# A change to a kernel

A Trainium2 kernel in raw Bass. Each change is traced through the code before it is run; then its result is given, and at the end why.

## The inputs

From the reference program:

~~~python
kernel_name = 'mk_flamingo_gated_d2_seqx_r8_4b49d9'
~~~

The reference program's inputs, by name, type and shape:

~~~text
x: float32 [8, 128, 128]
ctx_1024: float32 [8, 128, 128]
g_xattn: float32 [2]
g_ffn: float32 [2]
L0_xattn_wq: float32 [128, 128]
L0_xattn_bq: float32 [128]
L0_xattn_wk: float32 [128, 128]
L0_xattn_bk: float32 [128]
L0_xattn_wv: float32 [128, 128]
L0_xattn_bv: float32 [128]
L0_xattn_wo: float32 [128, 128]
L0_xattn_bo: float32 [128]
L0_ffn_Wg: float32 [16, 128]
L0_ffn_W1: float32 [16, 128, 128]
L0_ffn_b1: float32 [16, 128]
L0_ffn_W2: float32 [16, 128, 128]
L0_ffn_b2: float32 [16, 128]
L0_ffn_W3: float32 [16, 128, 128]
L0_ffn_b3: float32 [16, 128]
L1_xattn_Wq: float32 [128, 128]
L1_xattn_bq: float32 [128]
L1_xattn_Wk: float32 [128, 128]
L1_xattn_bk: float32 [128]
L1_xattn_Wv: float32 [128, 128]
L1_xattn_bv: float32 [128]
L1_ffn_weight: float32 [128, 128]
L1_ffn_aux_weight1: float32 [128, 128]
L1_ffn_aux_weight2: float32 [128, 128]
L1_ffn_bias: float32 [128]
~~~

## The kernel

This version passes the check below. Parts that the changes do not touch are left out, as marked.

~~~python
import numpy as np
import concourse.bass as bass
from concourse import mybir
from contextlib import ExitStack
F32 = mybir.dt.float32
F32R = mybir.dt.float32r
BF16 = mybir.dt.bfloat16
F16 = mybir.dt.float16
U32 = mybir.dt.uint32
ALU = mybir.AluOpType
ACT = mybir.ActivationFunctionType
AX = mybir.AxisListType.X
P = 128
D = 128
B = 8
HALVES = 2
HB = B // HALVES
HT = HB * P
T = B * P
H = 16
HD = D // H
E = 16
G = 4
EG = E // G
EPS = 1e-5
ROUTE_SCALE = 2.5
BIG = 3.0e38
TAKEN = 3.3e38
A_WK, A_WQ, A_ID, A_COL = 0, D, 2 * D, 3 * D
A_W = 3 * D + 4
(W_V, W_O, W_Q1, W_K1, W_F, W_A1, W_A2, W_G, W_LOW) = (0, 256, 384, 512, 640, 768, 896, 1024, 1024 + E)
B_W = W_LOW + G * G
Q_PARTS = (0, 0, 0, 1, 1, 2)
K_PARTS = (0, 1, 2, 0, 1, 0)
MAX_ROW = HD * len(Q_PARTS)
TWO_ONES = 0x3F803F80
GROUPS = 4
GH = H // GROUPS
NG = B * GROUPS
ST_LAG = 9
AV_LAG = ST_LAG + 3
VC = 3 * HD + 1
RING = 4
SETS = (range(0, HB), range(HB, HB + 2), range(HB + 2, B))
STEPS = NG + AV_LAG + GROUPS
EARLY = 2
CHUNKS = ((0, 2), (2, 5), (5, 10), (10, 16))
STEP_EXP = 42
STEP_N2 = 32
HRING = 4
WEB = 4
AHEAD = 2
def flamingo(nc, x, ctx_t, w_a, w_b, rows, gates, b2, w_big, b_cols, out):
    scale0 = float(HD) ** -0.5
    scale1 = float(D) ** -0.5
    web_dram = nc.dram_tensor("web_dram", [E, T], F32, kind="Internal").ap()
    stack = ExitStack()
    with stack:
        def sb(name, shape, dt=F32):
            return stack.enter_context(nc.sbuf_tensor(name, shape, dt))
        def sem(name):
            return stack.enter_context(nc.semaphore(name))
        def set_seqs(k):
            return slice(SETS[k].start, SETS[k].stop)
        def set_tok(k):
            return slice(SETS[k].start * P, SETS[k].stop * P)
        def set_cols(k):
            return slice(0, len(SETS[k]) * P)
        def norm_range(norm, k):
            return seqs_range(k) if norm <= 2 else SETS[k]
        def flat(ap):
            return ap.rearrange("p b t -> p (b t)")
        x0 = sb("x0", [P, B, D])
        x1 = sb("x1", [P, B, D])
        x2 = x0
        x3 = x1
        xn = sb("xn", [P, B, D])
        xn_t = sb("xn_t", [P, T])
        xh = sb("xh", [P, T], F32R)
        xl = sb("xl", [P, T], F32R)
        ctx_sb = sb("ctx_sb", [P, T])
        wa = sb("wa", [P, A_W])
        wb = sb("wb", [P, B_W])
        row_sb = sb("row_sb", [P, 4 * D])
        ones_row = sb("ones_row", [1, P])
        gate_sb = sb("gate_sb", [P, 4])
        tg = sb("tg", [P, 4])
        b2_sb = sb("b2_sb", [E, D])
        b2_twice = sb("b2_twice", [E, D])
        wh = sb("wh", [P, E, 3 * D], F32R)
# ... lines 91 to 125 left out
        with ExitStack() as first:
            def once(name, shape, dt=F32):
                return first.enter_context(nc.sbuf_tensor(name, shape, dt))
            pe = once("pe", [P, RING, GH * P])
            pe_free = flat(pe[:, :, :]).bitcast(BF16)
            parts = [once(f"parts{n}", [P, 3, HT], BF16) for n in range(2)]
            parts += [pe_free[:, n * 3 * HT:(n + 1) * 3 * HT].rearrange("p (s t) -> p s t", s=3) for n in range(2)]
            p1 = once("p1", [P, RING, GH * P], F16)
            p2 = once("p2", [P, RING, GH * P], F16)
        hh = sb("hh", [P, HRING, HT], F32R)
        hl = sb("hl", [P, HRING, HT], F32R)
        qs_free = qs[:, :, :].rearrange("p h t -> p (h t)").bitcast(F32)
        a1, th, uu, h0 = (qs_free[:, n * T:(n + 1) * T].rearrange("p (s t) -> p s t", s=2) for n in range(4))
        web, hw = (qs_free[:, n * T:(n + 2) * T].rearrange("p (s t) -> p s t", s=4) for n in (4, 6))
        ks_free = ks[:, :, :].rearrange("p h t -> p (h t)").bitcast(F32)
        y_t, q1_t, pr, pr_t, fft, x4 = (ks_free[:, n * T:(n + 1) * T] for n in range(6))
        pr, pr_t, fft, x4 = (t.rearrange("p (b t) -> p b t", b=B) for t in (pr, pr_t, fft, x4))
        w_first = ctx_sb[:, 0:EARLY * 3 * D].rearrange("p (e w) -> p e w", e=EARLY)
        w_rest = ks_free[:, 0:(E - EARLY) * 3 * D].rearrange("p (e w) -> p e w", e=E - EARLY)
        negm1 = sb("negm1", [P, 2, B])
        den1 = sb("den1", [P, 2, B])
        ps = stack.enter_context(nc.psum_tensor("ps", [P, 8, 512], F32))
        ident = wa[:, A_ID:A_ID + P]
        x_in, ctx_in = ([sem(f"{n}_in{h}") for h in range(HALVES)] for n in ("x", "ctx"))
        wa_in, wb_in, row_in, gate_in, b2_in, bcol_in = (
            sem(n) for n in ("wa_in", "wb_in", "row_in", "gate_in", "b2_in", "bcol_in"))
        rows_in = [sem(f"rows_in{n}") for n in range(4)]
        negm_in = [sem(f"negm_in{n}") for n in range(2)]
        web_in = [sem(f"web_in{n}") for n in range(WEB)]
        raw_in = [sem(f"raw_in{n}") for n in range(len(CHUNKS))]
        wt_out = sem("wt_out")
        out_done = sem("out_done")
# ... lines 158 to 164 left out
        v_proj, v_evac, v_bias, v_part1, v_rest, v_part2, v_done = (
            sem(n) for n in ("v_proj", "v_evac", "v_bias", "v_part1", "v_rest", "v_part2", "v_done"))
        k1_proj, k1_evac, wf_mm, wf_evac, tg_ready, identb_ready, xb_ready, bcol_ready = (
            sem(n) for n in ("k1_proj", "k1_evac", "wf_mm", "wf_evac", "tg_ready", "identb_ready", "xb_ready",
                             "bcol_ready"))
        s_ready, max_done, negm_ready, t_ready, t_evac = (
            sem(n) for n in ("s_ready", "max_done", "negm_ready", "t_ready", "t_evac"))
        st_ready, exp_done, p2_pool, p2_vec, av_done = (
            sem(n) for n in ("st_ready", "exp_done", "p2_pool", "p2_vec", "av_done"))
        o_done, o_proj, x1_done = (sem(n) for n in ("o_done", "o_proj", "x1_done"))
        x_split, gate_mm, gate_evac, gate_exp, wts_ready, wts_tr, wt_evac, b2_ready, b2_mm, low_done = (
            sem(n) for n in ("x_split", "gate_mm", "gate_evac", "gate_exp", "wts_ready", "wts_tr", "wt_evac",
                             "b2_ready", "b2_mm", "low_done"))
# ... lines 178 to 184 left out
        def wait(eng, s, count):
            if not isinstance(count, int) or count > 0:
                eng.wait_ge(s, count)
        def tok(b):
            return slice(b * P, (b + 1) * P)
        def half(h):
            return slice(h * HT, (h + 1) * HT)
        def seqs(h):
            return slice(h * HB, (h + 1) * HB)
        def seqs_range(h):
            return range(h * HB, (h + 1) * HB)
        def w_of(e):
            if isinstance(e, int) and e < EARLY:
                return w_first[:, e:e + 1, :]
            return w_rest[:, bass.ds(e - EARLY, 1), :]
        def by_vec(j):
            return j % GROUPS == GROUPS - 1
        def wait_p2(eng, j):
            if j >= 0:
                if by_vec(j):
                    eng.wait_ge(p2_vec, j // GROUPS + 1)
                else:
                    eng.wait_ge(p2_pool, j - j // GROUPS + 1)
        def t_before_negm(b):
            return b + max(0, b - 3)
        def t_before_o(b):
            return min(B, b + 4) + b
        NORMS = [(1, 0), (1, 1), (2, 0), (2, 1), (3, 0), (4, 0), (3, 1), (3, 2), (4, 1), (4, 2)]
        def norm_count(norm, h):
            return NORMS.index((norm, h)) + 1
        def stage_bank(stage, k):
            n = ("experts", "norm 3", "queries", "scores", "probabilities", "values", "norm 4", "last").index(stage)
            return (6, 0, 2)[k] + n % 2
        def norm_bank(norm, h):
            return 4 + h if norm == 1 else (0, 6)[h] if norm == 2 else stage_bank(f"norm {norm}", h)
        def gate_bank(h):
            return (1, 7)[h]
        def wts_bank(h):
            return (0, 6)[h]
        block = stack.enter_context(nc.Block())
        @block.sync
        def _(sp):
            x_t = x.rearrange("b t d -> t b d")
            sp.dma_start(x0[:, seqs(0), :], x_t[:, seqs(0), :]).then_inc(x_in[0], 16)
            sp.dma_start(wa[:, :], w_a).then_inc(wa_in, 16)
            sp.dma_start(x0[:, seqs(1), :], x_t[:, seqs(1), :]).then_inc(x_in[1], 16)
            for h in range(HALVES):
                sp.dma_start(ctx_sb[:, half(h)], ctx_t[:, half(h)]).then_inc(ctx_in[h], 16)
            sp.dma_start(wb[:, :], w_b).then_inc(wb_in, 16)
            sp.dma_start(row_sb[:, :], rows.partition_broadcast(P)).then_inc(row_in, 16)
            sp.dma_start(gate_sb[:, :], gates.partition_broadcast(P)).then_inc(gate_in, 16)
            for n in range(4):
                dst, terms = (qs, Q_PARTS) if n % 2 else (ks, K_PARTS)
                sp.wait_ge(pads, n + 1)
                for part, ready in enumerate((part1, part2, part3)):
                    sp.wait_ge(ready, n + 1)
                    for r, term in enumerate(terms):
                        if term == part:
                            sp.dma_start(dst[r * HD:(r + 1) * HD, :, half(n // 2)],
                                         parts[n][:, part, :]).then_inc(rows_in[n], 16)
            sp.dma_start(b2_sb[:, :], b2).then_inc(b2_in, 16)
            sp.dma_start(bcol[:, :, 1:3], b_cols).then_inc(bcol_in, 16)
            def bring_weights(c):
                lo, hi = CHUNKS[c]
                dst = w_first if c == 0 else w_rest[:, lo - EARLY:hi - EARLY, :]
                sp.dma_start(dst, w_big[:, lo:hi, :]).then_inc(raw_in[c], 16)
            sp.wait_ge(v_proj, 4)
            sp.wait_ge(k1_proj, 2)
            bring_weights(0)
            for b in range(B):
                sp.wait_ge(t_evac, t_before_negm(b) + 1)
                sp.dma_start(qs[MAX_ROW:MAX_ROW + 2, :, tok(b)], negm_rows[:, b % 2, :]).then_inc(negm_in[b % 2], 16)
            def store_weights(h):
                sp.wait_ge(wt_evac, h + 1)
                sp.dma_start(web_dram[:, half(h)], wt_t[:, half(h)]).then_inc(wt_out, 16)
                sp.wait_ge(wt_out, 16 * (h + 1))
            def spread(u, e, s, h):
                wait(sp, mult_done, u - (WEB - 1))
                sp.dma_start(web[:, s, :], web_dram[bass.ds(e, 1), half(h)].partition_broadcast(P))\
                    .then_inc(web_in[s], 16)
            sp.wait_ge(st_ready, NG)
            bring_weights(1)
            store_weights(0)
            for s in range(WEB):
                spread(s, s, s, 0)
            bring_weights(2)
            bring_weights(3)
            with sp.Fori(WEB, E - WEB + 1, WEB) as e:
                for s in range(WEB):
                    spread(e + s, e + s, s, 0)
            store_weights(1)
            with sp.Fori(0, E - WEB + 1, WEB) as e:
                for s in range(WEB):
                    spread(e + (E + s), e + s, s, 1)
            out_t = out.rearrange("b t d -> t b d")
            for k in range(len(SETS)):
                sp.wait_ge(x4_done, k + 1)
                sp.dma_start(out_t[:, set_seqs(k), :], x4[:, set_seqs(k), :]).then_inc(out_done, 16)
            sp.wait_ge(out_done, 16 * len(SETS))
        @block.gpsimd
        def _(pool):
            def root(norm, k):
                bs = norm_range(norm, k)
                pool.wait_ge(var_ready, norm_count(norm, k))
                pool.tensor_tensor(rstd[:, bs.start:bs.stop], var_eps[:, bs.start:bs.stop],
                                   minus_half[:, bs.start:bs.stop], ALU.pow).then_inc(rstd_ready, 1)
# ... lines 291 to 300 left out
            def add_bias(w, h):
                pool.wait_ge(v_evac, 2 * h + 2)
                v, bias = values[:, w, seqs(h), :], row_sb[:, (w + 1) * D:(w + 2) * D]
                pool.tensor_tensor(v, v, bias.unsqueeze(1).broadcast_to([P, HB, D]), ALU.add).then_inc(v_bias, 1)
            pool.wait_ge(row_in, 16)
            def values_rest(h):
                hv = slice(h * HB * H, (h + 1) * HB * H)
                vf = v0_flat[:, half(h)].rearrange("p (n d) -> p n d", d=HD)
                pool.wait_ge(v_part1, h + 1)
                pool.tensor_tensor(vf, vf, v_parts[:, hv, 2 * HD:3 * HD], ALU.subtract).then_inc(v_rest, 1)
            def values_third(h):
                hv = slice(h * HB * H, (h + 1) * HB * H)
                vf = v0_flat[:, half(h)].rearrange("p (n d) -> p n d", d=HD)
                pool.wait_ge(v_part2, h + 1)
                pool.tensor_tensor(v_parts[:, hv, 0:HD], vf, v_parts[:, hv, HD:2 * HD],
                                   ALU.subtract).then_inc(v_done, 1)
            def split13(e):
                pool.wait_ge(w_hi, e + 1)
                pool.tensor_tensor(wl[:, bass.ds(e, 1), 0:2 * D], w_of(e)[:, :, 0:2 * D],
                                   wh[:, bass.ds(e, 1), 0:2 * D].bitcast(F32), ALU.subtract).then_inc(w13_lo, 1)
# ... lines 321 to 324 left out
            for j in range(NG):
                if j == 5:
                    values_rest(1)
                if j == 7:
                    values_third(1)
                if j in (10, 13):
                    add_bias(1, (j - 10) // 3)
                if j == STEP_N2 - ST_LAG:
                    root(2, 0)
                if j in (NG - 6, NG - 2):
                    split13(0 if j == NG - 6 else 1)
                if not by_vec(j):
                    pool.wait_ge(exp_done, j + 1)
                    wait(pool, av_done, j - RING + 1)
                    pool.tensor_tensor(p2[:, j % RING, :], pe[:, j % RING, :], p1[:, j % RING, :],
                                       ALU.subtract).then_inc(p2_pool, 1)
            def weight(u, s, w):
                pool.wait_ge(web_in[w], (u - w) * (16 // WEB) + 16)
                pool.wait_ge(h0_done, u + 1)
                if not isinstance(u, int) or u >= HRING:
                    pool.wait_ge(lo_done[s], u - HRING + 2 - s)
                pool.tensor_tensor(hw[:, w, :], h0[:, s, :], web[:, w, :], ALU.mult).then_inc(mult_done, 1)
            def low_h(u, w):
                pool.wait_ge(hi_done, u + 1)
                pool.tensor_tensor(hl[:, w, :], hw[:, w, :], hh[:, w, :].bitcast(F32),
                                   ALU.subtract).then_inc(lo_done[1], 2)
            for u in range(2 * E):
                if EARLY <= u + AHEAD < E:
                    split13(u + AHEAD)
                if u >= 4 and u % 2 == 0:
                    low_h(u - 3, (u - 3) % HRING)
# ... lines 356 to 363 left out
        def _(act):
# ... lines 365 to 367 left out
            def first_part(n):
                col = A_COL + (1 - n % 2)
                act.wait_ge(proj_ready, n + 1)
                act.activation(parts[n][:, 0, :], ps[:, n, :], ACT.Identity, bias=wa[:, col:col + 1]).then_inc(part1, 1)
            def second_part(n):
                act.wait_ge(rest_ready, n + 1)
                act.activation(parts[n][:, 1, :], rest[:, n % 2, :], ACT.Copy).then_inc(part2, 1)
# ... lines 375 to 384 left out
            def values_out(n):
                act.wait_ge(v_proj, n + 1)
                act.activation(values[:, :, 2 * n:2 * n + 2, :],
                               ps[:, 6 + n % 2, :].rearrange("p (i w d) -> p w i d", i=2, w=2),
                               ACT.Copy).then_inc(v_evac, 1)
            def values_part(n, h):
                hv = slice(h * HB * H, (h + 1) * HB * H)
                act.wait_ge((v_bias, v_rest)[n], h + 1)
                act.activation(v_parts[:, hv, (2 - n) * HD:(3 - n) * HD],
                               v0_flat[:, half(h)].rearrange("p (n d) -> p n d", d=HD),
                               ACT.Copy).then_inc((v_part1, v_part2)[n], 1)
            values_out(0)
            values_out(1)
            for h in range(HALVES):
                act.wait_ge(k1_proj, h + 1)
                act.activation(k1_t[:, half(h)], ps[:, 4 + h, :], ACT.Identity,
                               bias=wa[:, A_COL + 3:A_COL + 4]).then_inc(k1_evac, 1)
            values_out(2)
            values_out(3)
            def norm_out(norm, k):
                bs = norm_range(norm, k)
                columns, src = slice(bs.start * P, bs.stop * P), ps[:, norm_bank(norm, k), 0:len(bs) * P]
                act.wait_ge(xn_tr, norm_count(norm, k))
                if norm == 2:
                    act.activation(xh[:, columns], src, ACT.Copy)
                act.activation(xn_t[:, columns], src, ACT.Copy).then_inc(xn_t_ready, 1)
            def gate_exponential(h):
                act.wait_ge(gate_evac, h + 1)
                act.activation(sg[:, seqs(h), :], raw[:, seqs(h), :], ACT.Exp, scale=-1.0).then_inc(gate_exp, 1)
            def high_w(e):
                if isinstance(e, int):
                    act.wait_ge(raw_in[[e < hi for lo, hi in CHUNKS].index(True)], 16)
                act.activation(wh[:, bass.ds(e, 1), :], w_of(e), ACT.Copy).then_inc(w_hi, 1)
            def high_h(u):
                w = u % HRING
                act.wait_ge(mult_done, u + 1)
                wait(act, w2_done, u - (HRING - 1))
                act.activation(hh[:, w, :], hw[:, w, :], ACT.Copy).then_inc(hi_done, 1)
            def first_product(u, e, s):
                act.wait_ge(a_ready, u + 1)
                wait(act, h0_done, u - 1)
                act.activation(a1[:, s, :], ps[:, s, :], ACT.Identity,
                               bias=bcol[:, bass.ds(e, 1), 1:2].rearrange("p e o -> p (e o)"))
                act.activation(th[:, s, :], ps[:, s, :], ACT.Tanh, scale=0.5,
                               bias=bcol[:, bass.ds(e, 1), 0:1].rearrange("p e o -> p (e o)")).then_inc(act_t, 1)
            for step in range(STEPS):
# ... lines 431 to 439 left out
                if step in (2, 3):
                    n = step - 2
                    act.wait_ge(wf_mm, n + 1)
                    act.activation(wf[:, n, :], ps[:, 7, 0:D], ACT.Copy).then_inc(wf_evac, 1)
                if step == 16:
                    act.wait_ge(bcol_in, 16)
                    act.activation(bcol[:, :, 0:1], bcol[:, :, 1:2], ACT.Copy, scale=0.5).then_inc(bcol_ready, 1)
                    act.wait_ge(b2_in, 16)
                    act.activation(b2_twice[:, :], b2_sb[:, :], ACT.Copy, scale=2.0).then_inc(b2_ready, 1)
                if step == STEP_N2 + 2:
                    norm_out(2, 0)
                if step == STEP_N2 + 4:
                    gate_exponential(0)
                if step in (STEP_EXP - 6, STEP_EXP - 4):
                    high_w(0 if step == STEP_EXP - 6 else 1)
                j = step - ST_LAG
                if j == 0:
                    act.wait_ge(rows_in[2], 16 * len(K_PARTS))
                    act.wait_ge(rows_in[3], 16 * len(Q_PARTS))
                if 0 <= j < NG:
                    act.wait_ge(st_ready, j + 1)
                    wait_p2(act, j - RING)
                    act.activation(pe[:, j % RING, :], ps[:, 2 + j % 2, :], ACT.Exp, scale=scale0)
                    wait(act, av_done, j - RING + 1)
# ... lines 464 to 470 left out
                        act.activation(negm_rows[:, b % 2, :], ps[0:2 * H, 6, 0:P // 2].bitcast(BF16),
                                       ACT.Copy).then_inc(t_evac, 1)
                    b = step // GROUPS - 4
                    if 0 <= b < B:
                        act.wait_ge(t_ready, t_before_o(b) + 1)
                        wait(act, o_proj, b - 1)
                        act.activation(o_t[:, b % 2, :], ps[:, 6, 0:P], ACT.Copy).then_inc(t_evac, 1)
                if step in (STEP_EXP + 1, STEP_EXP + 3):
                    u = (step - STEP_EXP - 1) // 2
                    high_w(u + AHEAD)
                    first_product(u, u, u)
            def y_out(k):
                h, first = divmod(SETS[k].start, HB)
                act.wait_ge(w2_done, E * (h + 1))
                act.activation(y_t[:, set_tok(k)], ps[:, 4 + h, first * P:(first + len(SETS[k])) * P],
                               ACT.Copy).then_inc(y_evac, 1)
            def queries(k):
                act.wait_ge(q1_mm, k + 1)
                act.activation(q1_t[:, set_tok(k)], ps[:, stage_bank("queries", k), set_cols(k)], ACT.Identity,
                               bias=wa[:, A_COL + 2:A_COL + 3]).then_inc(q1_evac, 1)
            def exponentials(k):
                act.wait_ge(negm1_done, k + 1)
                for i, b in enumerate(SETS[k]):
                    e = act.activation(pr[:, b, :], ps[:, stage_bank("scores", k), tok(i)], ACT.Exp, scale=scale1,
                                       bias=negm1[:, 1, b:b + 1], accum_out=den1[:, 0, b:b + 1])
                e.then_inc(p_done, 1)
            def last_tanh(k):
                act.wait_ge(f_mm, k + 1)
                act.activation(flat(fft[:, set_seqs(k), :]), ps[:, stage_bank("last", k), set_cols(k)],
                               ACT.Tanh).then_inc(f_tanh, 1)
            for u in range(EARLY, 2 * E):
                if u + AHEAD < E:
                    high_w(u + AHEAD)
                if u >= 3:
                    high_h(u - 3)
                first_product(u, u % E, u % 2)
                if u == 4:
                    norm_out(2, 1)
                if u == 7:
                    gate_exponential(1)
                if u == E + 3:
                    y_out(0)
                if u == E + 9:
                    norm_out(3, 0)
                if u == E + 11:
                    queries(0)
# ... lines 517 to 536 left out
        def _(pe_):
            def norm_turn(norm, k):
                pe_.wait_ge(xn_ready, norm_count(norm, k))
                turn_sequences(norm_range(norm, k), norm_bank(norm, k))
            def gate_scores(h):
                pe_.wait_ge(xn_t_ready, norm_count(2, h))
                for i in range(HB):
                    m = pe_.matmul(ps[:, gate_bank(h), i * E:(i + 1) * E], xn_t[:, tok(h * HB + i)],
                                   wb[:, W_G:W_G + E], start=True, stop=True)
                m.then_inc(gate_mm, 1)
            def turn_weights(h):
                pe_.wait_ge(wts_ready, h + 1)
                pe_.wait_ge(low_done, h + 1)
                for i in range(HB):
                    t = pe_.transpose(ps[0:E, wts_bank(h), tok(i)], wts[:, h * HB + i, :], ident)
                t.then_inc(wts_tr, 1)
            def turn_sequences(bs, bank):
                for i, b in enumerate(bs):
                    t = pe_.transpose(ps[:, bank, tok(i)], xn[:, b, :], ident)
                t.then_inc(xn_tr, 1)
# ... lines 557 to 566 left out
            def project_values(n):
                wait(pe_, v_evac, n - 1)
                for i in range(2):
                    m = pe_.matmul(ps[:, 6 + n % 2, i * 2 * D:(i + 1) * 2 * D], ctx_sb[:, tok(2 * n + i)],
                                   wb[:, W_V:W_V + 2 * D], start=True, stop=True)
                m.then_inc(v_proj, 1)
            pe_.wait_ge(wb_in, 16)
            project_values(0)
            project_values(1)
            for h in range(HALVES):
                pe_.matmul(ps[:, 4 + h, :], wb[:, W_K1:W_K1 + D], ctx_sb[:, half(h)], start=True,
                           stop=True).then_inc(k1_proj, 1)
            def up(u):
                h, e = divmod(u, E)
                wait(pe_, w13_lo, min(u, E - 1) + 1)
                for bank, col, freed, ready in ((u % 2, 0, act_t, a_ready), (2 + u % 2, D, h0_done, c_ready)):
                    wait(pe_, freed, u - 1)
                    cols = slice(col, col + D)
                    pe_.matmul(ps[:, bank, :], wh[:, e, cols], xh[:, half(h)], start=True, stop=False)
                    pe_.matmul(ps[:, bank, :], wh[:, e, cols], xl[:, half(h)], start=False, stop=False)
                    pe_.matmul(ps[:, bank, :], wl[:, e, cols], xh[:, half(h)], start=False,
                               stop=True).then_inc(ready, 1)
            for step in range(STEPS):
                if step in (1, 2):
                    project_values(step + 1)
                if step == 3:
                    pe_.wait_ge(v_evac, 4)
                    pe_.matmul(ps[:, 7, 0:D], wb[:, W_A1:W_A1 + D], wb[:, W_A2:W_A2 + D], start=True,
                               stop=True).then_inc(wf_mm, 1)
                if step == 4:
                    pe_.wait_ge(wf_evac, 1)
                    pe_.matmul(ps[:, 7, 0:D], wb[:, W_F:W_F + D], wf[:, 0, :], start=True, stop=True).then_inc(wf_mm, 1)
                if step == STEP_N2 + 2:
                    pe_.wait_ge(max_done, NG)
                    norm_turn(2, 0)
                if step == STEP_N2 + 3:
                    gate_scores(0)
                if step == STEP_N2 + 8:
                    turn_weights(0)
                j = step
                if j < NG:
                    b, g = divmod(j, GROUPS)
                    if j % (GROUPS * HB) == 0:
                        for n in (0, 1):
                            pe_.wait_ge(rows_in[2 * (b // HB) + n], 16 * len(Q_PARTS))
                    if j == 0:
                        pe_.wait_ge(rest_ready, 2)
# ... lines 614 to 619 left out
                if j == 0:
                    pe_.wait_ge(rest_ready, 4)
                if 0 <= j < NG:
                    b, g = divmod(j, GROUPS)
                    if g == 0:
# ... lines 625 to 631 left out
                if 0 <= j < NG:
# ... lines 633 to 637 left out
                    if g == 0:
                        wait(pe_, o_done, b - 1)
                    wait_p2(pe_, j)
                    for i in range(GH):
# ... lines 642 to 647 left out
                if step % GROUPS == 1:
# ... lines 649 to 658 left out
                    if 0 <= b < B:
                        pe_.wait_ge(o_done, b + 1)
                        wait(pe_, t_evac, t_before_o(b))
                        pe_.transpose(ps[:, 6, 0:P], o_nat[:, b % 2, :], ident).then_inc(t_ready, 1)
# ... lines 663 to 665 left out
                        pe_.wait_ge(t_evac, t_before_o(b) + 1)
                        if b == 0:
                            pe_.wait_ge(wf_evac, 2)
                        wait(pe_, x1_done, b)
                        pe_.matmul(ps[:, 7, 0:D], o_t[:, b % 2, :], wb[:, W_O:W_O + D], start=True,
                                   stop=True).then_inc(o_proj, 1)
                if step in (STEP_EXP, STEP_EXP + 2):
                    if step == STEP_EXP:
                        pe_.wait_ge(low_done, 1)
                        pe_.wait_ge(wt_evac, 1)
                        pe_.wait_ge(exp_done, NG)
                    up((step - STEP_EXP) // 2)
            def down(u):
                h, e = divmod(u, E)
                pe_.wait_ge(lo_done[u % 2], u + 2 - u % 2)
                wait(pe_, w2_lo, min(u, E - 1) + 1)
                y = ps[:, 4 + h, :]
                cols = slice(2 * D, 3 * D)
                pe_.matmul(y, wh[:, e, cols], hh[:, u % HRING, :], start=False, stop=False, skip_group_check=True)
                pe_.matmul(y, wh[:, e, cols], hl[:, u % HRING, :], start=False, stop=False, skip_group_check=True)
                pe_.matmul(y, wl[:, e, cols], hh[:, u % HRING, :], start=False, stop=True,
                           skip_group_check=True).then_inc(w2_done, 1)
            def open_sum(h):
                pe_.wait_ge(wt_evac, h + 1)
                pe_.matmul(ps[:, 4 + h, :], b2_twice[:, :], wt_t[:, half(h)], start=True, stop=True).then_inc(b2_mm, 1)
            def y_back(k):
                pe_.wait_ge(y_evac, k + 1)
                for i, b in enumerate(SETS[k]):
                    t = pe_.transpose(ps[:, stage_bank("experts", k), tok(i)], y_t[:, tok(b)], ident)
                t.then_inc(y_tr, 1)
            def queries(k):
                pe_.wait_ge(xn_t_ready, norm_count(3, k))
                pe_.matmul(ps[:, stage_bank("queries", k), set_cols(k)], wb[:, W_Q1:W_Q1 + D], xn_t[:, set_tok(k)],
                           start=True, stop=True).then_inc(q1_mm, 1)
            def scores(k):
                pe_.wait_ge(q1_evac, k + 1)
                for i, b in enumerate(SETS[k]):
                    m = pe_.matmul(ps[:, stage_bank("scores", k), tok(i)], q1_t[:, tok(b)], k1_t[:, tok(b)],
                                   start=True, stop=True)
                m.then_inc(s1_mm, 1)
            def turn_probabilities(k):
                pe_.wait_ge(p_done, k + 1)
                for i, b in enumerate(SETS[k]):
                    t = pe_.transpose(ps[:, stage_bank("probabilities", k), tok(i)], pr[:, b, :], ident)
                t.then_inc(p_tr, 1)
            def by_values(k):
                pe_.wait_ge(p_evac, k + 1)
                for i, b in enumerate(SETS[k]):
                    m = pe_.matmul(ps[:, stage_bank("values", k), tok(i)], pr_t[:, b, :], v1[:, b, :],
                                   start=True, stop=True)
                m.then_inc(av1_mm, 1)
            def last_product(k):
                bank = ps[:, stage_bank("last", k), :]
                pe_.wait_ge(var_ready, norm_count(4, k))
                pe_.matmul(bank[:, set_cols(k)].rearrange("p (b d) -> p b d", d=D), ones_row[:, :],
                           row_sb[0:1, 3 * D:4 * D].unsqueeze(1).broadcast_to([1, len(SETS[k]), D]), start=True,
                           stop=True)
                pe_.wait_ge(xn_t_ready, norm_count(4, k))
                for i, b in enumerate(SETS[k]):
                    m = pe_.matmul(bank[:, tok(i)], xn_t[:, tok(b)], wf[:, 1, :], start=False, stop=True,
                                   skip_group_check=True)
                m.then_inc(f_mm, 1)
            pe_.wait_ge(o_done, B)
            pe_.wait_ge(b2_ready, 1)
            open_sum(0)
            for u in range(EARLY, 2 * E):
                if u == E:
                    pe_.wait_ge(low_done, 2)
                up(u)
                if u >= HRING:
                    down(u - HRING)
                if u == 4:
                    pe_.wait_ge(x1_done, B)
                    norm_turn(2, 1)
                if u == 6:
# ... lines 741 to 778 left out
        def _(dve):
            chain = [0]
            def link(ins):
                chain[0] += 1
                ins.then_inc(vec, 1)
                dve.wait_ge(vec, chain[0])
            def statistics(src, bs):
                for b in bs:
                    s = dve.bn_stats(stats[:, b, :], src[:, b, :])
                link(s)
                for b in bs:
                    s = dve.bn_aggr(mv[:, b, :], stats[:, b, :])
                link(s)
                dve.tensor_scalar(var_eps[:, bs.start:bs.stop], mv[:, bs.start:bs.stop, 1:2]
                                  .rearrange("p b o -> p (b o)"), EPS, None, ALU.add).then_inc(var_ready, 1)
            def scaled(src, bs):
                for b in bs:
                    s = dve.tensor_scalar(xn[:, b, :], src[:, b, :], mv[:, b, 0:1], rstd[:, b:b + 1], ALU.subtract,
                                          ALU.mult)
                return s
            def normalise(norm, k, src):
                dve.wait_ge(rstd_ready, norm_count(norm, k))
                scaled(src, norm_range(norm, k)).then_inc(xn_ready, 1)
            def norm_low(h):
                dve.wait_ge(xn_t_ready, norm_count(2, h))
                dve.tensor_tensor(xl[:, half(h)], ps[:, norm_bank(2, h), :], xh[:, half(h)].bitcast(F32),
                                  ALU.subtract).then_inc(low_done, 1)
            def gate_out(h):
                dve.wait_ge(gate_mm, h + 1)
                dve.tensor_copy(raw[:, seqs(h), :], ps[:, gate_bank(h), 0:HB * E].rearrange("p (b e) -> p b e", b=HB))\
                    .then_inc(gate_evac, 1)
            def compare_groups(h):
                r, g = raw[:, seqs(h), :], gmax[:, seqs(h), :]
                dve.memset(cand[:, seqs(h), 0:4], BIG)
                dve.wait_ge(gate_evac, h + 1)
                link(dve.tensor_reduce(g.rearrange("p b g -> p (b g)"), r.rearrange("p b (g e) -> p (b g) e", g=G), AX,
                                       ALU.max))
                mine = g.unsqueeze(3).broadcast_to([P, HB, G, G])
                other = g.unsqueeze(2).broadcast_to([P, HB, G, G])
                dve.tensor_tensor(cmp_a[:, seqs(h)], other, mine, ALU.is_gt)
                link(dve.tensor_tensor(cmp_b[:, seqs(h)], other, mine, ALU.is_ge))
            def rank_groups(h):
                above, level, place = cmp_a[:, seqs(h)], cmp_b[:, seqs(h)], rank[:, seqs(h), :]
                before = wb[:, W_LOW:W_LOW + G * G].rearrange("p (g o) -> p g o", g=G).unsqueeze(1)\
                    .broadcast_to([P, HB, G, G])
                link(dve.tensor_tensor(level, level, before, ALU.mult))
                link(dve.tensor_tensor(above, above, level, ALU.max))
                link(dve.tensor_reduce(place, above, AX, ALU.add))
            def candidates(h):
                r, place = raw[:, seqs(h), :], rank[:, seqs(h), :]
                link(dve.tensor_scalar(place, place, 2.0, -BIG, ALU.is_ge, ALU.mult))
                link(dve.tensor_tensor(cand[:, seqs(h), 4:4 + E].rearrange("p b (g e) -> p b g e", g=G),
                                       r.rearrange("p b (g e) -> p b g e", g=G),
                                       place.unsqueeze(3).broadcast_to([P, HB, G, EG]), ALU.add))
                for b in seqs_range(h):
                    m = dve.max(top8[:, b, :], cand[:, b, :])
                link(m)
            def mark_chosen(h):
                for b in seqs_range(h):
                    m = dve.match_replace(left[:, b, :], top8[:, b, :], cand[:, b, :], TAKEN)
                link(m)
            def sigmoids(h):
                sig = sg[:, seqs(h)]
                dve.wait_ge(gate_exp, h + 1)
                link(dve.tensor_scalar(sig, sig, 1.0, None, ALU.add))
                link(dve.reciprocal(sig, sig))
            def share(h):
                sig, chosen, w, total = (t[:, seqs(h)] for t in (sg, left, wts, wsum))
                link(dve.scalar_tensor_tensor(w, chosen[:, :, 4:4 + E], (BIG + TAKEN) / 2, sig, ALU.is_ge, ALU.mult))
                link(dve.tensor_reduce(total, w, AX, ALU.add))
                link(dve.reciprocal(total, total))
                link(dve.tensor_scalar(total, total, ROUTE_SCALE / 2, None, ALU.mult))
                dve.tensor_tensor(w, w, total.unsqueeze(2).broadcast_to([P, HB, E]), ALU.mult).then_inc(wts_ready, 1)
            def weights_out(h):
                dve.wait_ge(wts_tr, h + 1)
                dve.tensor_copy(wt_t[:, half(h)], ps[0:E, wts_bank(h), :]).then_inc(wt_evac, 1)
            def low_h(u):
                w = u % HRING
                dve.wait_ge(hi_done, u + 1)
                dve.tensor_tensor(hl[:, w, :], hw[:, w, :], hh[:, w, :].bitcast(F32),
                                  ALU.subtract).then_inc(lo_done[u % 2], 2)
            def product(u):
                e, s = u % E, u % 2
                dve.wait_ge(act_t, u + 1)
                dve.scalar_tensor_tensor(uu[:, s, :], th[:, s, :], 1.0, a1[:, s, :], ALU.add,
                                         ALU.mult).then_inc(vec_u, 1)
                if u < E:
                    split2(e)
                dve.wait_ge(c_ready, u + 1)
                wait(dve, mult_done, u - 1)
                dve.wait_ge(vec_u, u + 1)
                dve.scalar_tensor_tensor(h0[:, s, :], ps[:, 2 + s, :], bcol[:, e, 2:3], uu[:, s, :], ALU.add,
                                         ALU.mult).then_inc(h0_done, 1)
            def split2(e):
                dve.wait_ge(w_hi, e + 1)
                dve.tensor_tensor(wl[:, bass.ds(e, 1), 2 * D:3 * D], w_of(e)[:, :, 2 * D:3 * D],
                                  wh[:, bass.ds(e, 1), 2 * D:3 * D].bitcast(F32), ALU.subtract).then_inc(w2_lo, 1)
# ... lines 876 to 890 left out
            dve.wait_ge(tg_ready, 1)
            dve.scalar_tensor_tensor(x0[:, :, :], row_sb[:, 0:D].unsqueeze(1).broadcast_to([P, B, D]), tg[:, 0:1],
                                     x0[:, :, :], ALU.mult, ALU.add).then_inc(xb_ready, 1)
            for step in range(STEPS):
                if step == STEP_N2:
                    dve.wait_ge(x1_done, HB)
                    statistics(x1, seqs_range(0))
                if step == STEP_N2 + 1:
                    normalise(2, 0, x1)
                if step == STEP_N2 + 3:
                    norm_low(0)
                if step == STEP_N2 + 4:
                    gate_out(0)
                if step == STEP_N2 + 5:
                    compare_groups(0)
                    rank_groups(0)
                if step == STEP_N2 + 6:
                    candidates(0)
                    mark_chosen(0)
                if step == STEP_N2 + 7:
                    sigmoids(0)
                    share(0)
                if step == STEP_N2 + 9:
                    weights_out(0)
                if step in (STEP_EXP + 1, STEP_EXP + 3):
                    u = (step - STEP_EXP - 1) // 2
                    product(u)
                j = step
                if j < NG:
                    b, g = divmod(j, GROUPS)
                    dve.wait_ge(s_ready, j + 1)
                    m = dve.tensor_reduce(negm[:, b % 2, g * GH:(g + 1) * GH],
                                          ps[:, j % 2, :].rearrange("p (i k) -> p i k", i=GH), AX, ALU.max,
                                          negate=True)
                    m.then_inc(max_done, 1)
                    if g == GROUPS - 1:
                        dve.wait_ge(max_done, j + 1)
                        wait(dve, t_ready, t_before_negm(b - 2) + 1 if b >= 2 else 0)
                        link(dve.tensor_copy(negm_parts[:, b % 2, 0:H], negm[:, b % 2, :]))
                        dve.tensor_tensor(negm_parts[:, b % 2, H:2 * H], negm[:, b % 2, :], negm_parts[:, b % 2, 0:H],
                                          ALU.subtract).then_inc(negm_ready, 1)
                j = step - ST_LAG - 1
                if 0 <= j < NG and by_vec(j):
                    dve.wait_ge(exp_done, j + 1)
                    wait(dve, av_done, j - RING + 1)
                    dve.tensor_tensor(p2[:, j % RING, :], pe[:, j % RING, :], p1[:, j % RING, :],
                                      ALU.subtract).then_inc(p2_vec, 1)
                if step % GROUPS == 0:
                    b = step // GROUPS - 4
                    if 0 <= b < B:
                        dve.wait_ge(av_done, GROUPS * (b + 1))
                        wait(dve, t_ready, t_before_o(b - 2) + 1 if b >= 2 else 0)
                        o = ps[:, 4 + b % 2, 0:H * VC].rearrange("p (h v) -> p h v", h=H)
                        dve.tensor_reduce(o_sum[:, b % 2, :].rearrange("p (h d) -> p h d", h=H),
                                          o[:, :, 0:3 * HD].rearrange("p h (t d) -> p h d t", t=3), AX, ALU.add)
                        link(dve.reciprocal(den[:, b % 2, :], o[:, :, 3 * HD:VC].rearrange("p h v -> p (h v)")))
                        dve.tensor_tensor(o_nat[:, b % 2, :].rearrange("p (h d) -> p h d", h=H),
                                          o_sum[:, b % 2, :].rearrange("p (h d) -> p h d", h=H),
                                          den[:, b % 2, :].unsqueeze(2).broadcast_to([P, H, HD]),
                                          ALU.mult).then_inc(o_done, 1)
                if step % GROUPS == 3:
                    b = step // GROUPS - 4
# ... lines 953 to 957 left out
            def after_experts(k):
                dve.wait_ge(y_tr, k + 1)
                link(dve.scalar_tensor_tensor(flat(x2[:, set_seqs(k), :]), ps[:, stage_bank("experts", k), set_cols(k)],
                                              tg[:, 2:3], flat(x1[:, set_seqs(k), :]), ALU.mult, ALU.add))
                statistics(x2, SETS[k])
            def maxima(k):
                dve.wait_ge(s1_mm, k + 1)
                link(dve.tensor_reduce(negm1[:, 0, set_seqs(k)],
                                       ps[:, stage_bank("scores", k), set_cols(k)].rearrange("p (b k) -> p b k", k=P),
                                       AX, ALU.max, negate=True))
                dve.tensor_scalar(negm1[:, 1, set_seqs(k)], negm1[:, 0, set_seqs(k)], scale1, None,
                                  ALU.mult).then_inc(negm1_done, 1)
            def probabilities_out(k):
                dve.wait_ge(p_tr, k + 1)
                dve.tensor_copy(flat(pr_t[:, set_seqs(k), :]),
                                ps[:, stage_bank("probabilities", k), set_cols(k)]).then_inc(p_evac, 1)
                link(dve.reciprocal(den1[:, 1, set_seqs(k)], den1[:, 0, set_seqs(k)]))
                link(dve.tensor_scalar(den1[:, 1, set_seqs(k)], den1[:, 1, set_seqs(k)], tg[:, 1:2], None, ALU.mult))
            def after_attention(k):
                dve.wait_ge(av1_mm, k + 1)
                for i, b in enumerate(SETS[k]):
                    m = dve.scalar_tensor_tensor(x3[:, b, :], ps[:, stage_bank("values", k), tok(i)],
                                                 den1[:, 1, b:b + 1], x2[:, b, :], ALU.mult, ALU.add)
                link(m)
                statistics(x3, SETS[k])
            def result(k):
                dve.wait_ge(f_tanh, k + 1)
                dve.scalar_tensor_tensor(x4[:, set_seqs(k), :], fft[:, set_seqs(k), :], tg[:, 3:4],
                                         x3[:, set_seqs(k), :], ALU.mult, ALU.add).then_inc(x4_done, 1)
            dve.wait_ge(x1_done, B)
            statistics(x1, seqs_range(1))
            for u in range(EARLY, 2 * E):
                if u >= 3 and u % 2:
                    low_h(u - 3)
                product(u)
                if u == 2:
                    normalise(2, 1, x1)
                if u == 5:
                    norm_low(1)
                if u == 6:
                    gate_out(1)
# ... lines 999 to 1039 left out
def kernel(**inputs):
# ... lines 1041 to 1043 left out
    def by_depth(a):
        return a.reshape(H, HD, -1).transpose(1, 0, 2).reshape(D, -1)
# ... lines 1046 to 1065 left out
    for name in arrays:
        arrays[name] = np.ascontiguousarray(arrays[name])
        args.append(nc.dram_tensor(name, arrays[name].shape, F32, kind="ExternalInput").ap())
    args.append(nc.dram_tensor("out", (B, P, D), F32, kind="ExternalOutput").ap())
# ... lines 1070 to 1073 left out
~~~

## The check

Each version is built for the chip and then run in the instruction-level simulator with its race detector on. The run must end, and the outputs must be finite and agree with the reference within bounds. A version can fail by a data race, a semaphore race, a deadlock, NaN or inf, wrong values, a read of memory that it has not written, or a refusal by the build. The simulator fills memory that was never written with NaN and refuses most reads of bytes that still belong to an earlier tile. The race detector takes semaphore waits and drains, with what follows from them, as order. Queue order serves between TensorE's matmuls and transposes, except in the row-tile case below; on another engine it does not order a compute instruction's write after an earlier compute instruction's read, whatever the distance. It also counts as data races, when nothing orders them, two engines on one PSUM bank and 32-partition quadrant, reads included; two matmuls from different row tiles of one tiling mode into one bank and quadrant; and two Pool instructions in which different Q7 cores both read or both write the same 16 partitions, the cores being counted from each operand's start partition. A wait on an engine's compute instruction covers its earlier compute instructions. Most reads of SBUF or PSUM bytes last written under another tensor's name are refused, padding included.

## Change 1, to the kernel above

~~~diff
--- before.py
+++ after.py
@@ -41,11 +41,14 @@
 AV_LAG = ST_LAG + 3
 VC = 3 * HD + 1
 RING = 4
+LOW_GROUPS = (15, 19, 24, 28)
 SETS = (range(0, HB), range(HB, HB + 2), range(HB + 2, B))
 STEPS = NG + AV_LAG + GROUPS
-EARLY = 2
-CHUNKS = ((0, 2), (2, 5), (5, 10), (10, 16))
+EARLY = 4
+CHUNKS = ((0, 4), (4, 7), (7, 11), (11, 16))
+STARTED = 2
 STEP_EXP = 42
+HIGH_STEPS = (20, 24, 28, 32)
 STEP_N2 = 32
 HRING = 4
 WEB = 4
@@ -140,7 +143,7 @@
         ks_free = ks[:, :, :].rearrange("p h t -> p (h t)").bitcast(F32)
         y_t, q1_t, pr, pr_t, fft, x4 = (ks_free[:, n * T:(n + 1) * T] for n in range(6))
         pr, pr_t, fft, x4 = (t.rearrange("p (b t) -> p b t", b=B) for t in (pr, pr_t, fft, x4))
-        w_first = ctx_sb[:, 0:EARLY * 3 * D].rearrange("p (e w) -> p e w", e=EARLY)
+        w_first = sb("w_first", [P, EARLY, 3 * D])
         w_rest = ks_free[:, 0:(E - EARLY) * 3 * D].rearrange("p (e w) -> p e w", e=E - EARLY)
         negm1 = sb("negm1", [P, 2, B])
         den1 = sb("den1", [P, 2, B])
@@ -220,7 +223,7 @@
         def gate_bank(h):
             return (1, 7)[h]
         def wts_bank(h):
-            return (0, 6)[h]
+            return (4, 6)[h]
         block = stack.enter_context(nc.Block())
         @block.sync
         def _(sp):
@@ -246,10 +249,8 @@
             sp.dma_start(bcol[:, :, 1:3], b_cols).then_inc(bcol_in, 16)
             def bring_weights(c):
                 lo, hi = CHUNKS[c]
-                dst = w_first if c == 0 else w_rest[:, lo - EARLY:hi - EARLY, :]
+                dst = w_first[:, :, :] if c == 0 else w_rest[:, lo - EARLY:hi - EARLY, :]
                 sp.dma_start(dst, w_big[:, lo:hi, :]).then_inc(raw_in[c], 16)
-            sp.wait_ge(v_proj, 4)
-            sp.wait_ge(k1_proj, 2)
             bring_weights(0)
             for b in range(B):
                 sp.wait_ge(t_evac, t_before_negm(b) + 1)
@@ -331,8 +332,8 @@
                     add_bias(1, (j - 10) // 3)
                 if j == STEP_N2 - ST_LAG:
                     root(2, 0)
-                if j in (NG - 6, NG - 2):
-                    split13(0 if j == NG - 6 else 1)
+                if j in LOW_GROUPS:
+                    split13(LOW_GROUPS.index(j))
                 if not by_vec(j):
                     pool.wait_ge(exp_done, j + 1)
                     wait(pool, av_done, j - RING + 1)
@@ -446,12 +447,12 @@
                     act.activation(bcol[:, :, 0:1], bcol[:, :, 1:2], ACT.Copy, scale=0.5).then_inc(bcol_ready, 1)
                     act.wait_ge(b2_in, 16)
                     act.activation(b2_twice[:, :], b2_sb[:, :], ACT.Copy, scale=2.0).then_inc(b2_ready, 1)
-                if step == STEP_N2 + 2:
+                if step == STEP_N2 + 3:
                     norm_out(2, 0)
-                if step == STEP_N2 + 4:
+                if step == STEP_N2 + 6:
                     gate_exponential(0)
-                if step in (STEP_EXP - 6, STEP_EXP - 4):
-                    high_w(0 if step == STEP_EXP - 6 else 1)
+                if step in HIGH_STEPS:
+                    high_w(HIGH_STEPS.index(step))
                 j = step - ST_LAG
                 if j == 0:
                     act.wait_ge(rows_in[2], 16 * len(K_PARTS))
@@ -477,7 +478,6 @@
                         act.activation(o_t[:, b % 2, :], ps[:, 6, 0:P], ACT.Copy).then_inc(t_evac, 1)
                 if step in (STEP_EXP + 1, STEP_EXP + 3):
                     u = (step - STEP_EXP - 1) // 2
-                    high_w(u + AHEAD)
                     first_product(u, u, u)
             def y_out(k):
                 h, first = divmod(SETS[k].start, HB)
@@ -498,12 +498,12 @@
                 act.wait_ge(f_mm, k + 1)
                 act.activation(flat(fft[:, set_seqs(k), :]), ps[:, stage_bank("last", k), set_cols(k)],
                                ACT.Tanh).then_inc(f_tanh, 1)
-            for u in range(EARLY, 2 * E):
-                if u + AHEAD < E:
-                    high_w(u + AHEAD)
+            for u in range(STARTED, 2 * E):
                 if u >= 3:
                     high_h(u - 3)
                 first_product(u, u % E, u % 2)
+                if EARLY <= u + AHEAD < E:
+                    high_w(u + AHEAD)
                 if u == 4:
                     norm_out(2, 1)
                 if u == 7:
@@ -596,12 +596,13 @@
                 if step == 4:
                     pe_.wait_ge(wf_evac, 1)
                     pe_.matmul(ps[:, 7, 0:D], wb[:, W_F:W_F + D], wf[:, 0, :], start=True, stop=True).then_inc(wf_mm, 1)
-                if step == STEP_N2 + 2:
+                if step == STEP_N2 + 3:
                     pe_.wait_ge(max_done, NG)
                     norm_turn(2, 0)
-                if step == STEP_N2 + 3:
+                if step == STEP_N2 + 5:
                     gate_scores(0)
-                if step == STEP_N2 + 8:
+                if step == STEP_N2 + 11:
+                    pe_.wait_ge(o_done, B - 1)
                     turn_weights(0)
                 j = step
                 if j < NG:
@@ -672,7 +673,7 @@
                 if step in (STEP_EXP, STEP_EXP + 2):
                     if step == STEP_EXP:
                         pe_.wait_ge(low_done, 1)
-                        pe_.wait_ge(wt_evac, 1)
+                        pe_.wait_ge(gate_evac, 1)
                         pe_.wait_ge(exp_done, NG)
                     up((step - STEP_EXP) // 2)
             def down(u):
@@ -728,7 +729,7 @@
             pe_.wait_ge(o_done, B)
             pe_.wait_ge(b2_ready, 1)
             open_sum(0)
-            for u in range(EARLY, 2 * E):
+            for u in range(STARTED, 2 * E):
                 if u == E:
                     pe_.wait_ge(low_done, 2)
                 up(u)
@@ -897,24 +898,24 @@
                     statistics(x1, seqs_range(0))
                 if step == STEP_N2 + 1:
                     normalise(2, 0, x1)
-                if step == STEP_N2 + 3:
+                if step == STEP_N2 + 4:
                     norm_low(0)
-                if step == STEP_N2 + 4:
+                if step == STEP_N2 + 5:
                     gate_out(0)
-                if step == STEP_N2 + 5:
                     compare_groups(0)
+                if step == STEP_N2 + 6:
                     rank_groups(0)
-                if step == STEP_N2 + 6:
+                if step == STEP_N2 + 7:
                     candidates(0)
+                if step == STEP_N2 + 8:
                     mark_chosen(0)
-                if step == STEP_N2 + 7:
                     sigmoids(0)
+                if step == STEP_N2 + 9:
                     share(0)
-                if step == STEP_N2 + 9:
+                if step == STEP_N2 + 11:
                     weights_out(0)
                 if step in (STEP_EXP + 1, STEP_EXP + 3):
-                    u = (step - STEP_EXP - 1) // 2
-                    product(u)
+                    product((step - STEP_EXP - 1) // 2)
                 j = step
                 if j < NG:
                     b, g = divmod(j, GROUPS)
@@ -986,7 +987,7 @@
                                          x3[:, set_seqs(k), :], ALU.mult, ALU.add).then_inc(x4_done, 1)
             dve.wait_ge(x1_done, B)
             statistics(x1, seqs_range(1))
-            for u in range(EARLY, 2 * E):
+            for u in range(STARTED, 2 * E):
                 if u >= 3 and u % 2:
                     low_h(u - 3)
                 product(u)
~~~

### Trace

1. The hunks in order.
 - Constants: LOW_GROUPS, HIGH_STEPS and STARTED are new. EARLY goes from 2 to 4, and CHUNKS becomes (0,4),(4,7),(7,11),(11,16).
 - `w_first`: was a view of `ctx_sb`, now `sb("w_first", [P, EARLY, 3 * D])`.
 - `wts_bank`: (0,6) becomes (4,6).
 - SP: the DMA destination gains `[:, :, :]`, and the waits on `v_proj` and `k1_proj` before `bring_weights(0)` are removed.
 - Pool: `split13(0..3)` at j = 15, 19, 24, 28.
 - ACT: `norm_out(2,0)` at step 35, `gate_exponential(0)` at 38, `high_w(0..3)` at 20, 24, 28, 32. The late loop starts at STARTED, with `high_w` placed after `first_product`.
 - PE: norm turn at 35, gate scores at 37, `turn_weights(0)` at 43 behind `o_done` >= 7. `up(0)` waits for `gate_evac` instead of `wt_evac`.
 - DVE: the routing stages move to steps 36 to 43.

2. `w_rest` indexing. It holds 12 experts, 12*384*4 = 18432 bytes, in `ks_free`. Chunk 1 writes slots 0:3, chunk 2 writes 3:7, chunk 3 writes 7:12. `w_of(e)` picks `w_first` for e < 4 and slot e-4 otherwise, so e = 4 reads slot 0 and e = 15 reads slot 11. `raw_in` is picked by the same CHUNKS. The indices agree.

3. Counts of `w_hi`. ACT emits 0 to 3 in the step loop. In the late loop u = 2 gives `high_w(4)` and u = 13 gives `high_w(15)`, 16 in total and in order. Pool emits `split13` 0 to 3 early, then `if EARLY <= u + AHEAD < E` gives 4 to 15. `up(u)` waits for `w13_lo` >= min(u,15)+1. The counts agree.

4. Can Pool and ACT block each other? Pool at j = 15 waits for `w_hi` 1, which ACT gives at step 20, while `exp_done` 16 comes at ACT step 24. At j = 19 Pool needs `w_hi` 2, from ACT step 24, before group 19's own exponential at step 28. At j = 24 it needs `w_hi` 3 from step 28, and at j = 28 it needs `w_hi` 4 from step 32. ACT at step 32 handles j = 23 and looks back at p2 group 19, which precedes Pool's j = 24. No cycle appears there.

5. PSUM for routing weights: does bank 4 collide with attention sums? `o = ps[:, 4 + b % 2, ...]` puts sequence 6 in bank 4 and sequence 7 in bank 5. PE waits for `o_done` >= 7, so DVE has finished reading sequence 6. `weights_out(0)` at DVE step 43 reads bank 4, and `open_sum(0)` writes it only after `wait_ge(wt_evac, h + 1)`. Bank 4 is ordered.

6. Banks 0 and 1 before `up(0)`. The norm turn in bank 0 follows `max_done` NG, and `low_done` 1 orders DVE's read of it before `up(0)`. Gate scores in bank 1 are released by `gate_evac` 1. `up(0)` needs nothing from bank 4, so dropping `wt_evac` loses no cover for banks 0 and 2.

7. DVE order: `gate_out` at 37 feeds `compare_groups` at 37 through `gate_evac`. The ranking is at 38, candidates at 39, `mark_chosen` and sigmoids at 40 after ACT's exponential at 38, `share` at 41, then PE's turn at 43 and `weights_out` at 43. DVE reaches step 43 without needing PE beyond `turn_weights`, which itself waits for `o_done` 7 from DVE step 40. No hang here.

8. Where does `w_first` lie? The temporaries sit in `with ExitStack() as first:`, which closes right after `p2`, and `hh` and `hl` are allocated after the close. Bass frees an SBUF tensor at context exit, so later tensors reuse that region. Sizes per partition, counting from the region's base:
 - `pe`: 4*512*4 = 8192, at 0..8192.
 - `parts0`, `parts1`: 3*512*2 = 3072 each, at 8192..14336.
 - `p1`: 4*512*2 = 4096, at 14336..18432.
 - `p2`: 4096, at 18432..22528.
 - After the close, `hh` takes 0..8192 and `hl` 8192..16384.
 - The views `qs_free` and `ks_free` allocate nothing, so `w_first`, 4*384*4 = 6144, takes 16384..22528.
 `w_first` therefore covers slots 2 and 3 of `p1` and all of `p2`. Formerly only `negm1` and `den1`, written in the last phase, followed `hl`.

9. Is the DMA into `w_first` ordered against use of `p1` and `p2`? `bring_weights(0)` now follows the row DMAs (behind `pads`, `part1` to `part3`), `b2` and `bcol` with no wait of its own. Its increment `raw_in[0]` is first waited for in `high_w(0)`, ACT step 20. Pool writes `p2[:, 0, :]` at j = 0 after `exp_done` 1. ACT's wait before j = 0 is on `rows_in[2]` and `rows_in[3]`, which show that the row copies landed but not the weights. The weight DMA is issued after the row DMAs and increments its own `raw_in[0]`, so the row semaphores say nothing about the weight DMA. SP does not wait for `av_done` or `st_ready` before this DMA either. The DMA's write of bytes 18432.. and Pool's write of `p2` slot 0 are unordered in both directions, and so are the DMA and the `p1` slots.

10. Does a later wait repair it? `high_w(0)` at step 20 waits for `raw_in[0]`, but groups j = 0 to 10 have passed through ACT by then, so it comes too late. It also reads `w_first[0]`, bytes 16384..17920, where `p1` slots 2 and 3 have been written in the same period. If the DMA landed first, that read meets p1's data, and attention writes continue until j = 31. The content would be damaged as well, but that comes after the unordered pair.

11. Space: the region's peak goes from 22528 to 22528 plus `negm1` and `den1`, a small growth. The full total cannot be formed because lines 91 to 125 are left out. The exact `p1` write is in left-out lines as well, but Pool's printed write of `p2` is enough.

12. Weighing: indices, counts, routing banks and step order hold. The new `w_first` shares bytes with live `p1` and `p2` while its DMA has no wait on attention. The unordered writes occur early, before the step 20 read of foreign bytes, so a data race is the expected first failure. A refused read of another tensor's bytes ranks second.

Verdict before the run: it fails with a data race (chance of passing: 6 in 100).

### Result

The version failed with a data race.

~~~text
RaceCondition: Single-core race (core 0)
WRITE(p2) without proper synchronization with prior op WRITE(w_first) that updates raw_in0 to 16, but this WRITE only waited on raw_in0 >= 0. The prior op is SDMA packets on HWDGE queue of SP (qSPDynamicHW) engines 0,1,2,3,4,5,6,7,8,9,10,11,12,13,14,15 (#34 on engine 0).
Prior Instruction I-102 :  SP DMACopy out=[dt.float32@w_first_set:[[1536, 128], [1, 1536]]] in=[dt.float32@w_big_set:[[6144, 128], [1, 1536]]] queue=qSPDynamicHW mode=Copy oob_is_err=True cce_op=AluOpType.bypass single_packet=False ant_dge_precooked=True  update:S[raw_in0]+=16
Current Instruction I-260 :  PL TensorTensor wait:S[exp_done]>=1 out=[dt.float16@p2_set:[[2048, 128], [1, 512]]] in=[dt.float32@pe_set:[[2048, 128], [1, 512]], dt.float16@p1_set:[[2048, 128], [1, 512]]] op=AluOpType.subtract  update:S[p2_pool]++1
~~~

## Trying a fix

Steps 8 and 9 found this fault: Pool's I-260 writes slot 0 of `p2`, offset 18432 in the freed region, inside `w_first`, while I-102 on SP may still be landing; `raw_in0` was only waited on for 0. The weights need bytes no running attention step uses.

~~~diff
--- before.py
+++ after.py
@@ -132,8 +132,8 @@
             pe = once("pe", [P, RING, GH * P])
             pe_free = flat(pe[:, :, :]).bitcast(BF16)
+            p1 = once("p1", [P, RING, GH * P], F16)
+            p2 = once("p2", [P, RING, GH * P], F16)
             parts = [once(f"parts{n}", [P, 3, HT], BF16) for n in range(2)]
             parts += [pe_free[:, n * 3 * HT:(n + 1) * 3 * HT].rearrange("p (s t) -> p s t", s=3) for n in range(2)]
-            p1 = once("p1", [P, RING, GH * P], F16)
-            p2 = once("p2", [P, RING, GH * P], F16)
         hh = sb("hh", [P, HRING, HT], F32R)
         hl = sb("hl", [P, HRING, HT], F32R)
@@ -252,4 +252,6 @@
                 dst = w_first[:, :, :] if c == 0 else w_rest[:, lo - EARLY:hi - EARLY, :]
                 sp.dma_start(dst, w_big[:, lo:hi, :]).then_inc(raw_in[c], 16)
+            sp.wait_ge(rows_in[0], 16 * len(K_PARTS))
+            sp.wait_ge(rows_in[1], 16 * len(Q_PARTS))
             bring_weights(0)
             for b in range(B):
~~~

With `pe`, `p1` and `p2` filling 0..16384, `parts0` and `parts1` take 16384..22528, exactly the bytes of `w_first`, at no extra space. Waits for 96 on `rows_in[0]` and `rows_in[1]` order the row reads before the weight DMA. `hl` now covers `p1` and `p2`, but its writes follow attention through `h0_done`, `mult_done` and `hi_done`. The main risks are a left-out use of `parts` and a second fault hidden by the first. Chance of passing: 82 in 100.

The patched version passed the check.

The run confirms that the reordered temporaries and the `rows_in` waits pass the check; it was not run on a chip. The patch cures the fault, keeps `EARLY = 4` and adds no space. It gives up an overlap: the first weight DMA now waits for the first half's row copies. The two hunks were not tested apart. That no left-out line uses `parts` against this layout was a guess, which the run does not contradict.

## Why change 1 failed

Two accesses to the same bytes, of which at least one is a write, need an order between them; the check states what counts as order, and the code's allocation order gives the overlap. In the first kernel `w_first` was a view of `ctx_sb`, allocated outside the `first` block, and the waits on `v_proj` and `k1_proj` guarded it.

A chip would be harmed: attention uses `p1` and `p2` through group 31, and the Trainium skill's DMA page gives only the completion semaphore as order.

The trace in hindsight. The forecast was right, by the real cause. Steps 8 and 9 decided it.

Step 4 is false in "p2 group 19, which precedes Pool's j = 24": 19 % 4 = 3, so DVE writes that group and ACT waits for `p2_vec` 5. Step 7 is false in "without needing PE beyond `turn_weights`": DVE waits for `gate_mm` at step 37 and for `av_done` 28 at step 40. Neither changes the verdict.

The doubt about `p1` slots 2 and 3 (step 9) rests on a left-out write; the message does not name it. The patched version settles that the moved routing steps and bank 4 pass the check. The run of the failing version stopped before the second fault of step 10, the foreign-byte read; the patched version does not have it.

To carry over. When an SBUF tensor is added after a context that has closed, or a view becomes a tensor of its own there, add up which freed tensors its place in the allocation order puts it over, and find what orders its first write, by a DMA or by an engine, after their last use.
